# A change to a kernel

A Trainium2 kernel in raw Bass. Each change is traced through the code before it is run; then its result is given, and at the end why.

## The inputs

From the reference program:

~~~python
kernel_name = 'mk_recurrent_d1_jaxref_r4_f74a61'
~~~

The reference program's inputs, by name, type and shape:

~~~text
L0_attn_x: float32 [16, 512, 256]
L0_attn_W_down: float32 [256, 128]
L0_attn_b_down: float32 [128]
L0_attn_W_in: float32 [128, 512]
L0_attn_conv_w: float32 [256, 4]
L0_attn_conv_b: float32 [256]
L0_attn_W_x: float32 [256, 64]
L0_attn_W_dt: float32 [32, 256]
L0_attn_b_dt: float32 [256]
L0_attn_A_log: float32 [256, 16]
L0_attn_D_skip: float32 [256]
L0_attn_W_out: float32 [256, 128]
L0_attn_ln_g: float32 [128]
L0_attn_ln_b: float32 [128]
L0_attn_W_up: float32 [128, 256]
L0_attn_b_up: float32 [256]
L0_ffn_gate: float32 [256, 8]
L0_ffn_W1: float32 [8, 256, 512]
L0_ffn_b1: float32 [8, 512]
L0_ffn_W2: float32 [8, 512, 256]
L0_ffn_b2: float32 [8, 256]
~~~

## The kernel

This version passes the check below. Parts that the changes do not touch are left out, as marked.

~~~python
from contextlib import ExitStack
import concourse.bass as bass
from concourse import mybir
ALU = mybir.AluOpType
ACT = mybir.ActivationFunctionType
AX = mybir.AxisListType
F32 = mybir.dt.float32
BF16 = mybir.dt.bfloat16
I32 = mybir.dt.int32
U32 = mybir.dt.uint32
P = 128
NSEQ, L, D = 16, 512, 256
TT = L // P
KD = D // P
BD = 128
DIN = 256
NH = DIN // P
NST = 16
TAPS = 4
DTR = 32
E, HID = 8, 512
KH = HID // P
TOP_K = 2
EPS = 1e-5
PAIRS = NST // 2
TOKENS = NSEQ * L
UNIT = 8
NU = TOKENS // (UNIT * P)
RING = 4
ROW = D + 2
SLOTS = 512
ST = SLOTS // P
REGION = TOKENS + SLOTS
NO_TOKEN = float(1 << 20)
TILE_PAIRS = 6
TILES = 3 * (2 * TILE_PAIRS + 1)
assert TILES >= (TOP_K * TOKENS + E * (SLOTS - 1)) // SLOTS
NT = TILES + 1
FRONT = ["V0", "V1", "Z0", "Z1", "X", "D0", "D1"]
BACK = ["M", "MT", "S0", "S1"]
JOB_AT = {(5, 0): "V0", (5, 1): "V1", (6, 0): "M", (6, 1): "Z0", (7, 0): "Z1", (8, 1): "X", (9, 0): "MT",
          (9, 1): "S0", (10, 0): "D0", (10, 1): "S1", (11, 0): "D1"}
STATES = 8
PAIR_LAG, SUM_LAG = 4, 5
LAST_SUM = 2 * (PAIRS - 1) + SUM_LAG - NST
TILE_JOBS = ["h0", "h1", "h2", "h3", "T0", "T1", "o0", "o1"]
def tile_jobs(q, n):
    m = q * NST + n
    return [(x // 8, TILE_JOBS[x % 8]) for x in range(3 * m // 2, 3 * (m + 1) // 2)]
MIXED = 4
MIX_AT = {}
for d in range(NSEQ):
    start = 4 + 4 * (d // 2)
    for stage, after in (("weigh", d % 2), ("silu", 2), ("product", 3 + d % 2), ("sum", 4 + d % 2)):
        MIX_AT.setdefault((start + after, stage), []).append(d)
LAST_STEP = 2 * NST
def scatters(q, n):
    found = []
    for m in range(2 * NST):
        for t, job in tile_jobs(0, m):
            if job[0] == "o" and min(m + 1, 2 * NST - 1) == q * NST + n:
                found.append((t, int(job[1])))
    return found
def build(nc, x, W_down, b_down, W_in, conv_w, conv_b, W_x, W_dt, b_dt, A_log, D_skip, W_out, ln_g, ln_b,
          W_up, b_up, gate, W1, b1, W2, b2, out, slots_dram, f_dram, s_dram):
    with ExitStack() as ctx:
        def sb(name, shape, dt=F32):
            return ctx.enter_context(nc.sbuf_tensor(name, shape, dt))
        def ps(name):
            return ctx.enter_context(nc.psum_tensor(name, [P, 512], F32))
        def sem(name):
            return ctx.enter_context(nc.semaphore(name))
# ... lines 73 to 94 left out
        ident = sb("ident", [P, P])
        before = sb("before", [P, P])
# ... lines 97 to 106 left out
        state = sb("state", [P, STATES, NH, L])
        c_wide = sb("c_wide", [P, 2, L])
        shared = sb("shared", [P, 11792])
        def part(*shape, of=shared):
            nonlocal taken
            size = 1
            for k in shape:
                size *= k
            flat = of[:, taken:taken + size]
            taken += size
            names = "abcd"[:len(shape)]
            if len(shape) == 1:
                return flat
            return flat.rearrange(f"p ({' '.join(names)}) -> p {' '.join(names)}",
                                  **{k: v for k, v in list(zip(names, shape))[1:]})
# ... lines 122 to 143 left out
        s_rows.append(part(TT, D, of=early))
# ... lines 145 to 208 left out
        pY = [ps("pY0"), ps("pY1")]
# ... lines 210 to 260 left out
        negabs_ready = sem("negabs_ready")
        dt_exp = sem("dt_exp")
        dt_ln = sem("dt_ln")
        onep_ready = sem("onep_ready")
        dt_rest = sem("dt_rest")
        dt_ready = sem("dt_ready")
        u_ready = sem("u_ready")
        b_wide_ready = sem("b_wide_ready")
        c_wide_ready = sem("c_wide_ready")
        c_copied = sem("c_copied")
        decay_ready = sem("decay_ready")
        drive_ready = sem("drive_ready")
        rows_loaded0 = sem("rows_loaded0")
        rows_loaded1 = sem("rows_loaded1")
        bc_mid_ready = sem("bc_mid_ready")
        scanned = sem("scanned")
        seen_ready = sem("seen_ready")
        paired = sem("paired")
        summed = sem("summed")
        y_read = sem("y_read")
        gated = sem("gated")
        m_stats_step = sem("m_stats_step")
        m_rstd_step = sem("m_rstd_step")
        mn_ready = sem("mn_ready")
        s_ready = sem("s_ready")
        s_stored = sem("s_stored")
        tile_loaded0 = sem("tile_loaded0")
        tile_loaded1 = sem("tile_loaded1")
        ffn_filled = sem("ffn_filled")
        ffn_free0 = sem("ffn_free0")
        ffn_free1 = sem("ffn_free1")
        b1_step = sem("b1_step")
        b1_tile_ready = sem("b1_tile_ready")
        index_step = sem("index_step")
        index_ready = sem("index_ready")
        y_ready = sem("y_ready")
        y_scattered0 = sem("y_scattered0")
# ... lines 298 to 328 left out
        def front_count(f, job):
            return f * len(FRONT) + FRONT.index(job) + 1
        def back_count(b, job):
            return b * len(BACK) + BACK.index(job) + 1
        def tile_pos(i, job):
            return 2 + i * len(TILE_JOBS) + TILE_JOBS.index(job) + 1
        def tile_of(k, q, t):
            return 6 * k + 3 * q + t, (q + t) % 2, 3 * k + (3 * q + t) // 2
        def later(s, n, back=4):
            return n >= back or not isinstance(s, int) or s > 0
        x_units = x.rearrange("s l d -> (s l) d").rearrange("(u c p) d -> u p c d", p=P, c=UNIT)
# ... lines 340 to 343 left out
        def column(v, n):
            return v.rearrange("(c p) -> p c", p=P) if n > 1 else v.rearrange("(p c) -> p c", c=1)
# ... lines 346 to 368 left out
        def _(sp):
            def load_unit(u):
                if u >= RING:
                    sp.wait_ge(r_scattered[u % RING], 16 * 2 * UNIT * (u // RING))
                sp.dma_start(rows[u % RING][:, :, 0:D], x_units[u]).then_inc(x_loaded[u % RING], 16)
            def tile_place(i):
                row = sp.value_load(tile_table[0:1, 0, bass.ds(i, 1)], min_val=0, max_val=E * REGION)
                return row, sp.value_load(tile_table[0:1, 1, bass.ds(i, 1)], min_val=0, max_val=E - 1)
            def load_rows(row, buf):
                sp.dma_start(slot_rows[buf], slots_dram[bass.ds(row, SLOTS), :].rearrange(
                    "(c p) w -> p c w", p=P)).then_inc(rows_loaded[buf], 16)
            def load_first(e, buf):
                sp.dma_start(w1[buf], W1[bass.ds(e, 1)].rearrange("o (k p) h -> p (o k) h", p=P)).then_inc(
                    tile_loaded[buf], 16)
            def load_second(e, buf):
                sp.dma_start(w2[buf], W2[bass.ds(e, 1)].rearrange("o (k p) d -> p (o k) d", p=P)).then_inc(
                    tile_loaded[buf], 16)
                sp.dma_start(b2_wide[buf], b2[bass.ds(e, 1)].rearrange("o d -> (o d)").partition_broadcast(P)).then_inc(
                    tile_loaded[buf], 16)
            def next_tile(i, buf, rows_only=False):
                sp.wait_ge(index_ready, i - 1)
                sp.wait_ge(ffn_free[1], 4 * i - 5)
                sp.sem_inc(sp_passed, 1)
                row, e = tile_place(i)
                load_rows(row, buf)
                if rows_only:
                    return
                load_first(e, buf)
                sp.wait_ge(y_ready, i - 1)
                sp.sem_inc(sp_passed, 1)
                load_second(e, buf)
            def store_s(b):
                sp.wait_ge(s_ready, b + 1)
                sp.dma_start(s_seqs[b], s_out[:, :, :]).then_inc(s_stored, 16)
            def load_mix(d):
                sp.dma_start(f_rows[d % MIXED], f_seqs[d]).then_inc(mf_loaded[d % MIXED], 16)
                if d < NSEQ - 1:
                    sp.wait_ge(s_stored, 16 * (d + 2))
                    sp.dma_start(s_rows[d % MIXED], s_seqs[d]).then_inc(msx_loaded[d % MIXED], 16)
            def load_x(d):
                if d >= MIXED:
                    sp.wait_ge(m_stored[d % MIXED], 16 * (d // MIXED))
                sp.dma_start(x_rows[d % MIXED], x_seqs[d]).then_inc(msx_loaded[d % MIXED], 16)
            def store_mix(d):
                sp.wait_ge(m_out, d + 1)
                sp.dma_start(out_seqs[d], x_rows[d % MIXED]).then_inc(m_stored[d % MIXED], 16)
# ... lines 415 to 469 left out
        def _(pe):
            mm = nc.tensor.matmul
            turn_banks = [pB[0], pB[1], pC, pY[0]]
            def turn_unit(u, j):
                pe.wait_ge(r_xn, u + 1)
                for k in range(KD):
                    for half in range(2):
                        bank = turn_banks[2 * k + half]
                        for c in range(4):
                            last = nc.tensor.transpose(bank[:, c * P:(c + 1) * P],
                                                       rows[j][:, 4 * half + c, k * P:(k + 1) * P], ident[:, :])
                        last.then_inc(r_turned, 1)
            def project_unit(u, j):
                pe.wait_ge(r_turn_read, 4 * u + 4)
                for c in range(UNIT):
                    for k in range(KD):
                        last = mm(pY[1][:, c * E:(c + 1) * E], xnT[j % 2][:, k, c * P:(c + 1) * P], w_gate[:, k, :],
                                  start=(k == 0), stop=(k == KD - 1))
                last.then_inc(r_logits, 1)
                if not isinstance(u, int) or u > 0:
                    pe.wait_ge(r_h_read, 2 * u)
                for half in range(2):
                    for k in range(KD):
                        last = mm(pF[half][:, :], w_down[:, k, :], xnT[j % 2][:, k, half * L:(half + 1) * L],
                                  start=(k == 0), stop=(k == KD - 1))
                    last.then_inc(r_h, 1)
            def place_unit(u, j):
                pe.wait_ge(r_mask, u + 1)
                picks = mask[:, j % 2, :, :]
                mm(pM[:, 0:UNIT * E], before[:, :], picks.rearrange("p c e -> p (c e)"), start=True, stop=True)
                mm(pM[:, UNIT * E:2 * UNIT * E], ones[:, :], picks.rearrange("p c e -> p e c"),
                   start=True, stop=True).then_inc(r_place, 1)
            def spread(s, q, n):
                g = s * NST + n
                if n == 0:
                    pe.wait_ge(split_step, 2 * (s + 1))
                    pe.wait_ge(bc_shifted, 2 * (s + 1))
                if later(s, n, 2):
                    pe.wait_ge(drive_ready, g - 1)
                mm(pB[n % 2][:, :], select[:, n, :], bc[:, q, :], start=True, stop=True).then_inc(b_wide_ready, 1)
                if later(s, n, 1):
                    pe.wait_ge(c_copied, g)
                mm(pC[:, :], select[:, NST + n, :], bc[:, q, :], start=True, stop=True).then_inc(c_wide_ready, 1)
            def add_up(s, pair):
                pe.wait_ge(paired, s * PAIRS + pair + 1)
                if pair == 0 and later(s, 0):
                    pe.wait_ge(y_read, s)
                for half in range(NH):
                    last = mm(pY[half][:, :], ident[:, :], state[:, 2 * pair % STATES, half, :],
                              start=(pair == 0), stop=(pair == PAIRS - 1), skip_group_check=True)
                last.then_inc(summed, 1)
            def add_up_at(s, n, first=False):
                if (n - SUM_LAG) % 2 == 0 and (n >= SUM_LAG or not first):
                    add_up(s if n >= SUM_LAG else s - 1, (n - SUM_LAG) // 2 % PAIRS)
            def front_job(f, q, job, back_done):
                if job != FRONT[0] or later(f, 0):
                    pe.wait_ge(front_drained, front_count(f, job) - 1)
                if back_done is not None:
                    pe.wait_ge(back_drained, back_done)
                i = int(job[1]) if len(job) > 1 else 0
                if job[0] == "V":
                    for t in range(TAPS):
                        last = mm(pM[:, :], w_conv[:, t, i * P:(i + 1) * P], h_all[:, f, t:t + L],
                                  start=(t == 0), stop=(t == TAPS - 1))
                elif job[0] == "Z":
                    last = mm(pM[:, :], w_in[:, DIN + i * P:DIN + (i + 1) * P], h_all[:, f, TAPS - 1:],
                              start=True, stop=True)
                elif job == "X":
                    pe.wait_ge(silu_done, f + 1)
                    for k in range(NH):
                        last = mm(pM[0:64, :], w_x[:, k, :], xz[:, q, k, :], start=(k == 0), stop=(k == NH - 1))
                else:
                    last = mm(pM[:, :], w_dt[32:64, i * P:(i + 1) * P], xdbl[32:64, :], start=True, stop=True)
                last.then_inc(front_filled, 1)
            def back_job(b, job, front_done):
                pe.wait_ge(front_drained, front_done)
                if job != BACK[0]:
                    pe.wait_ge(back_drained, back_count(b, job) - 1)
                if job == "M":
                    pe.wait_ge(gated, b + 1)
                    for c in range(TT):
                        for k in range(NH):
                            last = mm(pM[:, c * BD:(c + 1) * BD], skip[:, k, c * P:(c + 1) * P], w_out[:, k, :],
                                      start=(k == 0), stop=(k == NH - 1))
                elif job == "MT":
                    pe.wait_ge(mn_ready, b + 1)
                    for c in range(TT):
                        last = nc.tensor.transpose(pM[:, c * P:(c + 1) * P], m_sb[:, c, :], ident[:, :])
                else:
                    for c in range(2):
                        t = 2 * int(job[1]) + c
                        last = mm(pM[:, c * D:(c + 1) * D], mnT[:, t * P:(t + 1) * P], w_up_g[:, :],
                                  start=True, stop=True)
                last.then_inc(back_filled, 1)
            def turn_slots(buf):
                for k in range(KD):
                    for c in range(ST):
                        yield k, pF[k][:, c * P:(c + 1) * P], slot_rows[buf][:, c, k * P:(k + 1) * P]
            def expert_job(k, q, t, job):
                i, buf, done = tile_of(k, q, t)
                at = TILE_JOBS.index(job)
                bank, part_no = pF[at % 2], int(job[1])
                pe.wait_ge(ffn_free[at % 2], 1 + 4 * i + at // 2)
                if job == "h0":
                    pe.wait_ge(ffn_free[1], 1 + 4 * i)
                if job == "o0":
                    pe.wait_ge(ffn_free[1], 1 + 4 * i + 2)
                if job[0] == "h":
                    if job == "h0":
                        pe.wait_ge(tile_loaded[buf], 48 * (done + 1))
                    for kk in range(KD):
                        last = mm(bank[:, :], w1[buf][:, kk, part_no * P:(part_no + 1) * P], slotT[:, kk, :],
                                  start=(kk == 0), stop=(kk == KD - 1))
                elif job[0] == "T":
                    pe.wait_ge(rows_loaded[1 - buf], 16 * (done + 1 + buf))
                    for kk, dst, src in turn_slots(1 - buf):
                        if kk == part_no:
                            last = nc.tensor.transpose(dst, src, ident[:, :])
                else:
                    for c in range(2):
                        row_tile = 2 * part_no + c
                        for kk in range(KH):
                            last = mm(bank[:, c * D:(c + 1) * D], hT[:, kk, row_tile * P:(row_tile + 1) * P],
                                      w2[buf][:, kk, :], start=(kk == 0), stop=(kk == KH - 1))
                last.then_inc(ffn_filled, 1)
            def sequence(s, q, k=None, first=False, last=False):
                f_done, b_done = (s + 1) * len(FRONT), None
                def shared_bank_job(n, when):
                    nonlocal f_done, b_done
                    job = JOB_AT.get((n, when))
                    if job in FRONT and not last:
                        front_job(s + 1, 1 - q, job, b_done)
                        f_done = front_count(s + 1, job)
                    if job in BACK and not first:
                        back_job(s - 1, job, f_done)
                        b_done = back_count(s - 1, job)
                for n in range(NST):
                    spread(s, q, n)
                    add_up_at(s, n, first)
                    shared_bank_job(n, 0)
                    for t, job in tile_jobs(1 - q, n) if k is not None else []:
                        expert_job(k, 1 - q, t % 3, job)
                    shared_bank_job(n, 1)
            pe.wait_ge(dve_consts, 4)
            pe.wait_ge(taps_diag, TAPS * NH)
            for t in range(TAPS):
                for half in range(NH):
                    at = (t % 2) * DIN + half * P
                    last = mm(pF[t // 2][:, at:at + P], ones[:, :], tap_diag[:, t, half, :], start=True, stop=True)
                last.then_inc(taps_wide, 1)
            pe.wait_ge(lnb_wide, 1)
            pe.wait_ge(w_ready, n_small)
            mm(pM[:, 0:D], ln_b_wide[:, :], w_up[:, :], start=True, stop=True).then_inc(lnb_up, 1)
            pe.wait_ge(w_made, TAPS + 2)
            pe.wait_ge(consts_ready, n_consts)
            turn_unit(0, 0)
            project_unit(0, 0)
            def route_lap(lap, last=False):
                for j in range(RING):
                    u = lap * RING + j
                    place_unit(u, j)
                    if not last or j < RING - 1:
                        turn_unit(u + 1, (j + 1) % RING)
                        project_unit(u + 1, (j + 1) % RING)
            with pe.Fori(0, NU // RING - 1) as lap:
                route_lap(lap)
            route_lap(NU // RING - 1, last=True)
            pe.wait_ge(r_place_read, NU)
            pe.wait_ge(r_h_read, 2 * NU)
            for job in FRONT:
                front_job(0, 0, job, None)
            sequence(0, 0, first=True)
            pe.wait_ge(rows_loaded[0], 16)
            for k, dst, src in turn_slots(0):
                ins = nc.tensor.transpose(dst, src, ident[:, :])
                if dst is not None and k == 0:
                    last0 = ins
            last0.then_inc(ffn_filled, 1)
            ins.then_inc(ffn_filled, 1)
            with pe.Fori(0, TILE_PAIRS) as k:
                sequence(2 * k + 1, 1, k)
                sequence(2 * k + 2, 0, k)
            sequence(NSEQ - 3, 1, TILE_PAIRS)
            sequence(NSEQ - 2, 0)
            sequence(NSEQ - 1, 1, last=True)
            for pair in range((NST - SUM_LAG + 1) // 2, PAIRS):
                add_up(NSEQ - 1, pair)
            for job in BACK:
                back_job(NSEQ - 1, job, NSEQ * len(FRONT))
        @block.scalar
        def _(act):
            act_fn, copy = nc.scalar.activation, nc.scalar.copy
            def rstd(count, step, stats, mv, log, dst):
                act.wait_ge(stats, 2 * count)
                act_fn(log, mv[:, :, 1], ACT.Ln, bias=eps_c[:, :]).then_inc(step, 1)
                act.wait_ge(step, 2 * count - 1)
                act_fn(dst, log, ACT.Exp, scale=-0.5).then_inc(step, 1)
            def unit_rstd(u):
                rstd(u + 1, r_rstd, r_stats, ln_mv, ln_log[:, :], ln_rstd[:, :])
            def drain_turned(u, j):
                for k in range(KD):
                    for half in range(2):
                        act.wait_ge(r_turned, 4 * u + 2 * k + half + 1)
                        copy(xnT[j % 2][:, k, half * L:(half + 1) * L], [pB[0], pB[1], pC, pY[0]][2 * k + half][:, :]
                             ).then_inc(r_turn_read, 1)
            def drain_bottleneck(u):
                for half in range(2):
                    act.wait_ge(r_h, 2 * u + half + 1)
                    act.sem_inc(act_passed, 1)
                    act_fn(h_all[:, 2 * u + half, TAPS - 1:], pF[half][:, :], ACT.Identity,
                           bias=b_down_c[:, :]).then_inc(r_h_read, 1)
            def unit_exp(u):
                act.wait_ge(r_step, 12 * u + 3)
                act_fn(lexp[:, :, :], lexp[:, :, :], ACT.Exp).then_inc(r_exp, 1)
            def c_copy(s, n):
                g = s * NST + n
                act.wait_ge(c_wide_ready, g + 1)
                if later(s, n, 2):
                    act.wait_ge(seen_ready, g - 1)
                copy(c_wide[:, n % 2, :], pC[:, :]).then_inc(c_copied, 1)
            def decays(s, q, n):
                g = s * NST + n
                if n == 0:
                    act.wait_ge(dt_ready, s + 1)
                if later(s, n, 2):
                    act.wait_ge(scanned, g - 1)
                for half in range(NH):
                    last = act_fn(decay[:, n % 2, half, 1:], dt[:, q, half, 1:], ACT.Exp,
                                  scale=a_neg[:, half, n:n + 1])
                last.then_inc(decay_ready, 1)
            def drain_slots(i, job):
                part_no = int(job[1])
                act.wait_ge(ffn_filled, tile_pos(i - 1, job) if not isinstance(i, int) or i > 0 else part_no + 1)
                copy(slotT[:, part_no, :], pF[part_no][:, :]).then_inc(ffn_free[part_no], 1)
            def expert_drain(k, q, t, job):
                i, buf, done = tile_of(k, q, t)
                part_no = int(job[1])
                if job[0] == "h":
                    at = TILE_JOBS.index(job)
                    act.wait_ge(ffn_filled, tile_pos(i, job))
                    if job == "h0":
                        act.wait_ge(b1_tile_ready, i + 1)
                    act_fn(hT[:, part_no, :], pF[at % 2][:, :], ACT.Relu,
                           bias=b1_tile[:, buf, part_no:part_no + 1]).then_inc(ffn_free[at % 2], 1)
                elif job[0] == "T":
                    drain_slots(i + 1, job)
# ... lines 716 to 733 left out
            def silu_front(f, q):
                act.wait_ge(front_drained, front_count(f, "Z1"))
                act_fn(xz[:, q, :, :], xz[:, q, :, :], ACT.Silu).then_inc(silu_done, 1)
            def middle_part(f):
                act.wait_ge(split_step, 2 * f + 1)
                copy(bc_mid[:, :], bc_rest[:, :]).then_inc(bc_mid_ready, 1)
            def shift_parts(f, q):
                act.wait_ge(split_step, 2 * f + 2)
                copy(bc[32:64, q, :], bc_mid[:, :]).then_inc(bc_shifted, 1)
                copy(bc[64:96, q, :], bc_rest[:, :]).then_inc(bc_shifted, 1)
            def dt_exps(f, q):
                act.wait_ge(negabs_ready, f + 1)
                act_fn(u_sb[:, q, :, :], dt_m[:, :, :], ACT.Exp).then_inc(dt_exp, 1)
                act.wait_ge(dt_exp, f + 1)
                act_fn(dt[:, q, :, :], u_sb[:, q, :, :], ACT.Ln, bias=1.0).then_inc(dt_ln, 1)
            def back_copy(b, job):
                act.wait_ge(back_filled, back_count(b, job))
                src = pM[:, :].rearrange("p (c m) -> p c m", c=TT) if job == "M" else pM[:, :]
                copy(m_sb if job == "M" else mnT, src).then_inc(back_drained, 1)
            def front_step(f, q, n, when):
                if JOB_AT.get((n, when)) in FRONT:
                    front_drain(f, q, JOB_AT[n, when])
                if (n, when) == (7, 0):
                    silu_front(f, q)
                if (n, when) == (10, 1):
                    middle_part(f)
                if (n, when) == (12, 0):
                    shift_parts(f, q)
                    dt_exps(f, q)
            def back_step(b, n, when):
                if JOB_AT.get((n, when)) in ("M", "MT"):
                    back_copy(b, JOB_AT[n, when])
                if (n, when) == (7, 1):
                    rstd(b + 1, m_rstd_step, m_stats_step, m_mv, m_log[:, :], m_rstd[:, :])
            def sequence(s, q, k=None, first=False, last=False):
                for n in range(NST):
                    c_copy(s, n)
                    decays(s, q, n)
                    for when in range(2):
                        if not last:
                            front_step(s + 1, 1 - q, n, when)
                        if not first:
                            back_step(s - 1, n, when)
                        for t, job in tile_jobs(1 - q, n) if k is not None and when == 0 else []:
                            expert_drain(k, 1 - q, t % 3, job)
                    if isinstance(s, int) and s >= NSEQ - 2:
                        mix_step((s - NSEQ + 2) * NST + n)
            def mix_step(step):
                for d in MIX_AT.get((step, "silu"), []):
                    act.wait_ge(m_added, d + 1)
                    both = f_rows[d % MIXED]
                    act_fn(both[:, :, 0:D], both[:, :, 0:D], ACT.Silu).then_inc(m_silu, 1)
# ... lines 786 to 792 left out
            drain_turned(0, 0)
            def route_lap(lap, last=False):
                for j in range(RING):
                    u = lap * RING + j
                    unit_exp(u)
                    there_is_next = not last or j < RING - 1
                    if there_is_next:
                        unit_rstd(u + 1)
                    drain_bottleneck(u)
                    if there_is_next:
                        drain_turned(u + 1, (j + 1) % RING)
# ... lines 804 to 824 left out
        def _(dve):
            tt, ts, stt = nc.vector.tensor_tensor, nc.vector.tensor_scalar, nc.vector.scalar_tensor_tensor
            reduce, vcopy = nc.vector.tensor_reduce, nc.vector.tensor_copy
            def statistics(count, step, n, src, stats, mv):
                for c in range(n):
                    last = nc.vector.bn_stats(stats[:, c, :], src(c))
                last.then_inc(step, 1)
                dve.wait_ge(step, 2 * count - 1)
                dve.sem_inc(dve_passed, 1)
                for c in range(n):
                    last = nc.vector.bn_aggr(mv[:, c, :], stats[:, c, :])
                last.then_inc(step, 1)
                dve.wait_ge(step, 2 * count)
            def measure_unit(u, j, laps):
                dve.wait_ge(x_loaded[j], 16 * (laps + 1))
                statistics(u + 1, r_stats, UNIT, lambda c: rows[j][:, c, 0:D], ln_stats, ln_mv)
            def normalise_unit(u, j):
                dve.wait_ge(r_rstd, 2 * (u + 1))
                for c in range(UNIT):
                    last = ts(rows[j][:, c, 0:D], rows[j][:, c, 0:D], ln_mv[:, c, 0:1], ln_rstd[:, c:c + 1],
                              ALU.subtract, ALU.mult)
                last.then_inc(r_xn, 1)
            def wide(v):
                return v.unsqueeze(2).broadcast_to([P, UNIT, E])
# ... lines 849 to 851 left out
                def step(ins):
                    nonlocal count
                    ins.then_inc(r_step, 1)
                    count = count + 1
                    dve.wait_ge(r_step, count)
# ... lines 857 to 877 left out
            def weigh_unit(u, j):
                count = 15 * u
                def step2(ins):
                    nonlocal count
                    ins.then_inc(r_step2, 1)
                    count = count + 1
                    dve.wait_ge(r_step2, count)
# ... lines 885 to 908 left out
                step2(vcopy(rows[j][:, :, D], token2))
                step2(ts(token2, token2, float(2 * UNIT * P), None, ALU.add))
                step2(reduce(rows[j][:, :, D + 1], e_hi[:, :, :], AX.X, ALU.add))
                step2(reduce(gate_hi[:, bass.ds(u * UNIT, UNIT)], w_hi[:, :, :], AX.X, ALU.add))
                step2(reduce(gate_lo[:, bass.ds(u * UNIT, UNIT)], w_lo[:, :, :], AX.X, ALU.add))
                dve.sem_inc(r_slots, 1)
            def make_table():
                count = 0
                def step(ins):
                    nonlocal count
                    ins.then_inc(table_step, 1)
                    count += 1
                    dve.wait_ge(table_step, count)
                def tiles_by(v):
                    return v.unsqueeze(1).broadcast_to([P, NT, E])
                step(tt(counts[:, :], next_slot[:, :], list_start, ALU.subtract))
                step(tt(over_mark[:, :, :], counts[:, :].unsqueeze(2).broadcast_to([P, E, 16]),
                        tile_marks.unsqueeze(1).broadcast_to([P, E, 16]), ALU.is_gt))
                step(reduce(tiles_in[:, :], over_mark[:, :, :], AX.X, ALU.add))
                step(nc.vector.tensor_tensor_scan(tiles_end[:, :], ones[:, 0:E], tiles_in[:, :], 0.0,
                                                  ALU.mult, ALU.add))
                step(tt(past[:, :, :], tile_no.unsqueeze(2).broadcast_to([P, NT, E]), tiles_by(tiles_end[:, :]),
                        ALU.is_ge))
                step(reduce(tile_expert[:, :], past[:, :, :], AX.X, ALU.add))
                step(tt(past[:, :, :], past[:, :, :], tiles_by(tiles_end[:, :]), ALU.mult))
                step(reduce(tile_first[:, :], past[:, :, :], AX.X, ALU.max))
                step(tt(tile_row[:, :], tile_no, tile_first[:, :], ALU.subtract))
                step(ts(tile_row[:, :], tile_row[:, :], float(SLOTS), None, ALU.mult))
                step(stt(tile_row[:, :], tile_expert[:, :], float(REGION), tile_row[:, :], ALU.mult, ALU.add))
                step(ts(tile_table[:, 0, :], tile_row[:, :], float(E * REGION), None, ALU.min))
                step(ts(tile_expert[:, :], tile_expert[:, :], float(E - 1), None, ALU.min))
                step(vcopy(tile_table[:, 1, :], tile_expert[:, :]))
                step(vcopy(list_end[:, :], next_slot[:, :]))
                dve.sem_inc(table_ready, 1)
            def pair_up(s, pair):
                dve.wait_ge(seen_ready, s * NST + 2 * pair + 2)
                a = 2 * pair % STATES
                tt(state[:, a, :, :], state[:, a, :, :], state[:, a + 1, :, :], ALU.add).then_inc(paired, 1)
            def pair_up_at(s, n, first=False):
                if (n - PAIR_LAG) % 2 == 0 and (n >= PAIR_LAG or not first):
                    pair_up(s if n >= PAIR_LAG else s - 1, (n - PAIR_LAG) // 2 % PAIRS)
            def scan(s, q, n):
                g = s * NST + n
                dve.wait_ge(b_wide_ready, g + 1)
                if n == 0:
                    dve.wait_ge(u_ready, s + 1)
                if later(s, n, STATES):
                    pairs_used = s * PAIRS + n // 2 - STATES // 2 + 1
                    dve.wait_ge(summed if n % 2 == 0 else paired, pairs_used)
                tt(state[:, n % STATES, :, :], u_sb[:, q, :, :],
                   pB[n % 2][:, :].unsqueeze(1).broadcast_to([P, NH, L]), ALU.mult).then_inc(drive_ready, 1)
                dve.wait_ge(drive_ready, g + 1)
                dve.wait_ge(decay_ready, g + 1)
                place = state[:, n % STATES, :, :].rearrange("p h t -> p (h t)")
                nc.vector.tensor_tensor_scan(place, decay[:, n % 2, :, :].rearrange("p h t -> p (h t)"), place,
                                             0.0, ALU.mult, ALU.add).then_inc(scanned, 1)
            def pick_bias(i, buf):
                dve.wait_ge(b1_ready, 16)
                ts(expert_is[:, :], expert_no, tile_expert[:, bass.ds(i, 1)], None, ALU.is_equal).then_inc(b1_step, 1)
                dve.wait_ge(b1_step, 2 * i + 1)
                tt(b1_pick[:, :, :], b1_c[:, :, :].rearrange("p e c -> p c e"),
                   expert_is[:, :].unsqueeze(1).broadcast_to([P, KH, E]), ALU.mult).then_inc(b1_step, 1)
                dve.wait_ge(b1_step, 2 * i + 2)
                reduce(b1_tile[:, buf, :], b1_pick[:, :, :], AX.X, ALU.add).then_inc(b1_tile_ready, 1)
            def expert_drain(k, q, t, job):
                i, buf, done = tile_of(k, q, t)
                if job == "T0":
# ... lines 976 to 979 left out
                    dve.wait_ge(index_step, i + 1)
                    tt(y_index[:, buf, :], slot_rows[buf][:, :, D], is_high[:, :], ALU.add).then_inc(index_ready, 1)
                    pick_bias(i + 1, 1 - buf)
                if job[0] != "o":
                    return
                at, part_no = TILE_JOBS.index(job), int(job[1])
                if job == "o0":
                    dve.wait_ge(tile_loaded[buf], 48 * (done + 1))
                dve.wait_ge(ffn_filled, tile_pos(i, job))
                tt(y_rows[buf][:, 2 * part_no:2 * part_no + 2, :], pF[at % 2][:, :].rearrange("p (c d) -> p c d", c=2),
                   b2_wide[buf].unsqueeze(1).broadcast_to([P, 2, D]), ALU.add).then_inc(ffn_free[at % 2], 1)
                if job == "o1":
                    dve.wait_ge(ffn_free[1], 1 + 4 * i + at // 2 + 1)
                    dve.wait_ge(ffn_free[0], 1 + 4 * i + at // 2 + 1)
                    dve.sem_inc(y_ready, 1)
            def front_step(f, q, n, when):
                if (n, when) == (11, 1):
                    dve.wait_ge(front_drained, front_count(f, "D1"))
                    if later(f, 0):
                        dve.wait_ge(u_ready, f)
                    stt(dt_m[:, :, :], dt_v[:, :, :], -1.0, dt_v[:, :, :], ALU.mult, ALU.min).then_inc(
                        negabs_ready, 1)
                if (n, when) == (12, 1):
                    dve.wait_ge(dt_exp, f + 1)
                    ts(dt_m[:, :, :], u_sb[:, q, :, :], 1.0, 1.0, ALU.add, ALU.subtract).then_inc(onep_ready, 1)
                if (n, when) == (14, 0):
                    dve.wait_ge(dt_rest, 2 * (f + 1))
                    stt(dt[:, q, :, :], dt_v[:, :, :], 0.0, dt_m[:, :, :], ALU.max, ALU.add).then_inc(dt_ready, 1)
            def skip_term(b, qb):
                dve.wait_ge(summed, PAIRS * (b + 1))
                for half in range(NH):
                    last = stt(skip[:, half, :], xz[:, qb, half, :], d_skip_c[:, half:half + 1],
                               pY[half][:, :], ALU.mult, ALU.add)
                last.then_inc(y_read, 1)
            def back_step(b, n, when):
                if (n, when) == (7, 0):
                    dve.wait_ge(back_drained, back_count(b, "M"))
                    statistics(b + 1, m_stats_step, TT, lambda c: m_sb[:, c, :], m_stats, m_mv)
                if (n, when) == (8, 0):
                    dve.wait_ge(m_rstd_step, 2 * (b + 1))
                    for c in range(TT):
                        last = ts(m_sb[:, c, :], m_sb[:, c, :], m_mv[:, c, 0:1], m_rstd[:, c:c + 1],
                                  ALU.subtract, ALU.mult)
                    last.then_inc(mn_ready, 1)
                job = JOB_AT.get((n, when))
                if job in ("S0", "S1"):
                    j = int(job[1])
                    if j == 0:
                        dve.wait_ge(s_stored, 16 * (b + 1))
                    dve.wait_ge(back_filled, back_count(b, job))
                    tt(s_out[:, 2 * j:2 * j + 2, :], pM[:, :].rearrange("p (c d) -> p c d", c=2),
                       up_const[:, :].unsqueeze(1).broadcast_to([P, 2, D]), ALU.add).then_inc(back_drained, 1)
                    if j == 1:
                        dve.wait_ge(back_drained, back_count(b, "S1"))
                        dve.sem_inc(s_ready, 1)
            def sequence(s, q, k=None, first=False, last=False):
                for n in range(NST):
                    pair_up_at(s, n, first)
                    scan(s, q, n)
                    if n == LAST_SUM and not first:
                        skip_term(s - 1, 1 - q)
                    for when in range(2):
                        if not last:
                            front_step(s + 1, 1 - q, n, when)
                        if not first:
                            back_step(s - 1, n, when)
                        for t, job in tile_jobs(1 - q, n) if k is not None and when == 0 else []:
                            expert_drain(k, 1 - q, t % 3, job)
                    if isinstance(s, int) and s >= NSEQ - 2:
                        mix_step((s - NSEQ + 2) * NST + n)
            def mix_step(step):
                for d in MIX_AT.get((step, "weigh"), []):
                    both = f_rows[d % MIXED]
                    dve.wait_ge(mf_loaded[d % MIXED], 16 * (d // MIXED + 1))
                    for c in range(TT):
                        last = ts(both[:, c, 0:D], both[:, c, 0:D], gate_lo[:, d * TT + c:d * TT + c + 1], None,
                                  ALU.mult)
                    last.then_inc(m_weighted, 1)
                    dve.wait_ge(m_weighted, d + 1)
                    for c in range(TT):
                        last = stt(both[:, c, 0:D], both[:, c, D:], gate_hi[:, d * TT + c:d * TT + c + 1],
                                   both[:, c, 0:D], ALU.mult, ALU.add)
                    last.then_inc(m_added, 1)
                for d in MIX_AT.get((step, "sum"), []):
                    dve.wait_ge(m_mixed, d + 1)
                    tt(x_rows[d % MIXED], s_rows[d % MIXED], x_rows[d % MIXED], ALU.add).then_inc(m_out, 1)
            nc.vector.memset(ones[:, :], 1.0).then_inc(dve_consts, 1)
            nc.vector.memset(eps_c[:, :], EPS).then_inc(dve_consts, 1)
# ... lines 1068 to 1073 left out
            for t in range(TAPS):
                for half in range(NH):
                    ts(tap_diag[:, t, half, :], ident[:, :], conv_w_c[:, half, t:t + 1], None, ALU.mult).then_inc(
                        taps_diag, 1)
            ts(ln_b_wide[:, :], ones[:, :], ln_b_c[:, :], None, ALU.mult).then_inc(lnb_wide, 1)
# ... lines 1079 to 1082 left out
            dve.wait_ge(lnb_up, 1)
            tt(up_const[:, :], up_const[:, :], pM[:, 0:D], ALU.add).then_inc(w_made, 1)
            ts(w_up_g[:, :], w_up[:, :], ln_g_c[:, :], None, ALU.mult).then_inc(w_made, 1)
            dve.wait_ge(w_made, TAPS + 2)
# ... lines 1087 to 1096 left out
            normalise_unit(0, 0)
            def route_lap(lap, last=False):
                for j in range(RING):
                    u = lap * RING + j
                    there_is_next = not last or j < RING - 1
                    if there_is_next:
                        measure_unit(u + 1, (j + 1) % RING, lap + (j + 1) // RING)
                    choose_unit(u, j)
                    if there_is_next:
                        normalise_unit(u + 1, (j + 1) % RING)
                    weigh_unit(u, j)
            with dve.Fori(0, NU // RING - 1) as lap:
                route_lap(lap)
            route_lap(NU // RING - 1, last=True)
            make_table()
            for n in range(NST):
                for when in range(2):
                    front_step(0, 0, n, when)
            sequence(0, 0, first=True)
            pick_bias(0, 0)
            with dve.Fori(0, TILE_PAIRS) as k:
                sequence(2 * k + 1, 1, k)
                sequence(2 * k + 2, 0, k)
            sequence(NSEQ - 3, 1, TILE_PAIRS)
            sequence(NSEQ - 2, 0)
            sequence(NSEQ - 1, 1, last=True)
            for pair in range((NST - PAIR_LAG + 1) // 2, PAIRS):
                pair_up(NSEQ - 1, pair)
            skip_term(NSEQ - 1, 1)
            for step in range(LAST_STEP, LAST_STEP + 4):
                mix_step(step)
            for n in range(NST):
                for when in range(2):
                    back_step(NSEQ - 1, n, when)
            mix_step(LAST_STEP + 4)
            mix_step(LAST_STEP + 5)
        @block.gpsimd
        def _(pool):
            tt, copy = nc.gpsimd.tensor_tensor, nc.gpsimd.tensor_copy
            def scatter_unit(u, j):
                pool.wait_ge(r_slots, u + 1)
                pool.sem_inc(pool_passed, 1)
                for c in range(UNIT):
                    for index in (slot_lo, slot_hi):
                        nc.gpsimd.indirect_dma_start(
                            slots_dram, bass.IndirectOffsetOnAxis(ap=index[:, j, c:c + 1], axis=0),
                            rows[j][:, c, :], None).then_inc(r_scattered[j], 16)
            def scatter_tile(k, q, t, half):
                i, buf, done = tile_of(k, q, t)
                pool.wait_ge(index_ready, i + 1)
                pool.wait_ge(ffn_free[half], 1 + 4 * i + 4)
                pool.sem_inc(pool_passed, 1)
                for c in range(2 * half, 2 * half + 2):
                    nc.gpsimd.indirect_dma_start(
                        f_dram, bass.IndirectOffsetOnAxis(ap=y_index[:, buf, c:c + 1], axis=0),
                        y_rows[buf][:, c, :], None, bounds_check=2 * TOKENS - 1,
                        oob_is_err=False).then_inc(y_scattered[buf], 16)
            def see(s, n):
                g = s * NST + n
                pool.wait_ge(scanned, g + 1)
                pool.wait_ge(c_copied, g + 1)
                tt(state[:, n % STATES, :, :], state[:, n % STATES, :, :],
                   c_wide[:, n % 2, :].unsqueeze(1).broadcast_to([P, NH, L]), ALU.mult).then_inc(seen_ready, 1)
            def front_step(f, q, n):
                if n == 9:
# ... lines 1162 to 1166 left out
                if n == 13:
# ... lines 1168 to 1170 left out
                    pool.wait_ge(dt_ln, f + 1)
                    tt(dt_m[:, :, :], dt_m[:, :, :], dt[:, q, :, :], ALU.add).then_inc(dt_rest, 1)
                if n == 14:
                    pool.wait_ge(dt_ready, f + 1)
                    pool.wait_ge(silu_done, f + 1)
                    tt(u_sb[:, q, :, :], dt[:, q, :, :], xz[:, q, 0:NH, :], ALU.mult).then_inc(u_ready, 1)
            def gate_y(b, qb):
                pool.wait_ge(y_read, b + 1)
                tt(skip[:, :, :], skip[:, :, :], xz[:, qb, NH:, :], ALU.mult).then_inc(gated, 1)
            def mix_step(step):
                for d in MIX_AT.get((step, "product"), []):
                    pool.wait_ge(m_silu, d + 1)
                    rounds = d // MIXED
                    block_out = s_rows[d % MIXED] if d < NSEQ - 1 else s_out[:, :, :]
                    pool.wait_ge(msx_loaded[d % MIXED], 32 * rounds + (32 if d < NSEQ - 1 else 16))
                    if d == NSEQ - 1:
                        pool.wait_ge(s_ready, NSEQ)
                    tt(s_rows[d % MIXED], block_out, f_rows[d % MIXED][:, :, 0:D], ALU.mult).then_inc(m_mixed, 1)
            def sequence(s, q, k=None, first=False, last=False, tiles_before=0):
                for n in range(NST):
                    see(s, n)
                    if n == LAST_SUM and not first:
                        gate_y(s - 1, 1 - q)
                    if not last:
                        front_step(s + 1, 1 - q, n)
                    for t, half in scatters(1 - q, n):
                        if k is not None or t < tiles_before:
                            scatter_tile(TILE_PAIRS if k is None else k, t // 3, t % 3, half)
                    if isinstance(s, int) and s >= NSEQ - 2:
                        mix_step((s - NSEQ + 2) * NST + n)
            nc.gpsimd.memset(ident[:, :], 0.0).then_inc(pool_memset, 1)
            nc.gpsimd.memset(before[:, :], 1.0).then_inc(pool_memset, 1)
            nc.gpsimd.memset(select[:, :, :], 0.0).then_inc(pool_memset, 1)
# ... lines 1204 to 1245 left out
_INS = ["L0_attn_x", "L0_attn_W_down", "L0_attn_b_down", "L0_attn_W_in", "L0_attn_conv_w", "L0_attn_conv_b",
# ... lines 1247 to 1249 left out
def kernel(**inputs):
# ... lines 1251 to 1256 left out
    for name in _INS:
        a = _np.ascontiguousarray(inputs[name])
        arrays[f"in_{name}_dram"] = a
        args.append(nc.dram_tensor(f"in_{name}_dram", a.shape, _mybir.dt.from_np(a.dtype), kind="ExternalInput").ap())
    args.append(nc.dram_tensor("out_0_dram", (NSEQ, L, D), _mybir.dt.from_np(_np.dtype("float32")),
                               kind="ExternalOutput").ap())
    f32 = _mybir.dt.from_np(_np.dtype("float32"))
    args.append(nc.dram_tensor("slots_dram", (E * REGION + SLOTS, ROW), f32).ap())
    args.append(nc.dram_tensor("f_dram", (TOP_K * TOKENS, D), f32).ap())
    args.append(nc.dram_tensor("s_dram", (TOKENS, D), f32).ap())
# ... lines 1267 to 1270 left out
~~~

## The check

Each version is built for the chip and then run in the instruction-level simulator with its race detector on. The run must end, and the outputs must be finite and agree with the reference within bounds. A version can fail by a data race, a semaphore race, a deadlock, NaN or inf, wrong values, a read of memory that it has not written, or a refusal by the build. The simulator fills memory that was never written with NaN and refuses most reads of bytes that still belong to an earlier tile.

## Change 1, to the kernel above

~~~diff
--- before.py
+++ after.py
@@ -41,8 +41,22 @@
 JOB_AT = {(5, 0): "V0", (5, 1): "V1", (6, 0): "M", (6, 1): "Z0", (7, 0): "Z1", (8, 1): "X", (9, 0): "MT",
           (9, 1): "S0", (10, 0): "D0", (10, 1): "S1", (11, 0): "D1"}
 STATES = 8
-PAIR_LAG, SUM_LAG = 4, 5
-LAST_SUM = 2 * (PAIRS - 1) + SUM_LAG - NST
+LAST_SUM = 4
+def together(s):
+    return 1 if isinstance(s, int) and s >= NSEQ - 2 else 4
+def sums_before(s):
+    per_sequence = NST // 4
+    return per_sequence * s if not isinstance(s, int) else sum(NST // together(b) for b in range(s))
+def groups_at(s, n, lag):
+    due = []
+    for b, m in ((s, n), (s - 1, n + NST)):
+        size = together(b)
+        if (m - lag[size]) % size == 0 and 0 <= (m - lag[size]) // size < NST // size:
+            if not isinstance(b, int) or b >= 0:
+                due.append((b, (m - lag[size]) // size))
+    return due
+SUM_LAG = {4: 8, 1: 4}
+FOUR_LAG = {4: 6, 1: -1}
 TILE_JOBS = ["h0", "h1", "h2", "h3", "T0", "T1", "o0", "o1"]
 def tile_jobs(q, n):
     m = q * NST + n
@@ -276,6 +290,7 @@
         scanned = sem("scanned")
         seen_ready = sem("seen_ready")
         paired = sem("paired")
+        foured = sem("foured")
         summed = sem("summed")
         y_read = sem("y_read")
         gated = sem("gated")
@@ -510,17 +525,18 @@
                 if later(s, n, 1):
                     pe.wait_ge(c_copied, g)
                 mm(pC[:, :], select[:, NST + n, :], bc[:, q, :], start=True, stop=True).then_inc(c_wide_ready, 1)
-            def add_up(s, pair):
-                pe.wait_ge(paired, s * PAIRS + pair + 1)
-                if pair == 0 and later(s, 0):
+            def add_up(s, group):
+                size = together(s)
+                if size == 4:
+                    pe.wait_ge(foured, s * (NST // 4) + group + 1)
+                else:
+                    pe.wait_ge(seen_ready, s * NST + group + 1)
+                if group == 0 and later(s, 0):
                     pe.wait_ge(y_read, s)
                 for half in range(NH):
-                    last = mm(pY[half][:, :], ident[:, :], state[:, 2 * pair % STATES, half, :],
-                              start=(pair == 0), stop=(pair == PAIRS - 1), skip_group_check=True)
+                    last = mm(pY[half][:, :], ident[:, :], state[:, (group * size + size - 1) % STATES, half, :],
+                              start=(group == 0), stop=(group == NST // size - 1), skip_group_check=True)
                 last.then_inc(summed, 1)
-            def add_up_at(s, n, first=False):
-                if (n - SUM_LAG) % 2 == 0 and (n >= SUM_LAG or not first):
-                    add_up(s if n >= SUM_LAG else s - 1, (n - SUM_LAG) // 2 % PAIRS)
             def front_job(f, q, job, back_done):
                 if job != FRONT[0] or later(f, 0):
                     pe.wait_ge(front_drained, front_count(f, job) - 1)
@@ -605,7 +621,8 @@
                         b_done = back_count(s - 1, job)
                 for n in range(NST):
                     spread(s, q, n)
-                    add_up_at(s, n, first)
+                    for b, group in groups_at(s, n, SUM_LAG):
+                        add_up(b, group)
                     shared_bank_job(n, 0)
                     for t, job in tile_jobs(1 - q, n) if k is not None else []:
                         expert_job(k, 1 - q, t % 3, job)
@@ -652,8 +669,10 @@
             sequence(NSEQ - 3, 1, TILE_PAIRS)
             sequence(NSEQ - 2, 0)
             sequence(NSEQ - 1, 1, last=True)
-            for pair in range((NST - SUM_LAG + 1) // 2, PAIRS):
-                add_up(NSEQ - 1, pair)
+            for n in range(LAST_SUM + 1):
+                for b, group in groups_at(NSEQ, n, SUM_LAG):
+                    if b < NSEQ:
+                        add_up(b, group)
             for job in BACK:
                 back_job(NSEQ - 1, job, NSEQ * len(FRONT))
         @block.scalar
@@ -940,21 +959,37 @@
                 step(vcopy(tile_table[:, 1, :], tile_expert[:, :]))
                 step(vcopy(list_end[:, :], next_slot[:, :]))
                 dve.sem_inc(table_ready, 1)
-            def pair_up(s, pair):
-                dve.wait_ge(seen_ready, s * NST + 2 * pair + 2)
-                a = 2 * pair % STATES
-                tt(state[:, a, :, :], state[:, a, :, :], state[:, a + 1, :, :], ALU.add).then_inc(paired, 1)
-            def pair_up_at(s, n, first=False):
-                if (n - PAIR_LAG) % 2 == 0 and (n >= PAIR_LAG or not first):
-                    pair_up(s if n >= PAIR_LAG else s - 1, (n - PAIR_LAG) // 2 % PAIRS)
+            def add_pair(s, group, pair):
+                a = 4 * group % STATES + 2 * pair
+                dve.wait_ge(seen_ready, s * NST + 4 * group + 2 * pair + 2)
+                tt(state[:, a + 1, :, :], state[:, a, :, :], state[:, a + 1, :, :], ALU.add).then_inc(paired, 1)
+            def add_four(s, group):
+                a = 4 * group % STATES
+                dve.wait_ge(paired, s * PAIRS + 2 * group + 2)
+                tt(state[:, a + 3, :, :], state[:, a + 1, :, :], state[:, a + 3, :, :], ALU.add).then_inc(foured, 1)
+            def add_states_at(s, n):
+                for pair in range(2):
+                    for b, group in groups_at(s, n, {4: 4 + 2 * pair, 1: -1}):
+                        if together(b) == 4:
+                            add_pair(b, group, pair)
+                for b, group in groups_at(s, n, FOUR_LAG):
+                    if together(b) == 4:
+                        add_four(b, group)
             def scan(s, q, n):
                 g = s * NST + n
                 dve.wait_ge(b_wide_ready, g + 1)
                 if n == 0:
                     dve.wait_ge(u_ready, s + 1)
                 if later(s, n, STATES):
-                    pairs_used = s * PAIRS + n // 2 - STATES // 2 + 1
-                    dve.wait_ge(summed if n % 2 == 0 else paired, pairs_used)
+                    b, m = (s, n - STATES) if n >= STATES else (s - 1, n - STATES + NST)
+                    if together(b) == 1:
+                        dve.wait_ge(summed, sums_before(b) + m + 1)
+                    elif m % 4 == 3:
+                        dve.wait_ge(summed, sums_before(b) + m // 4 + 1)
+                    elif m % 4 == 1:
+                        dve.wait_ge(foured, b * (NST // 4) + m // 4 + 1)
+                    else:
+                        dve.wait_ge(paired, b * PAIRS + m // 2 + 1)
                 tt(state[:, n % STATES, :, :], u_sb[:, q, :, :],
                    pB[n % 2][:, :].unsqueeze(1).broadcast_to([P, NH, L]), ALU.mult).then_inc(drive_ready, 1)
                 dve.wait_ge(drive_ready, g + 1)
@@ -1006,7 +1041,7 @@
                     dve.wait_ge(dt_rest, 2 * (f + 1))
                     stt(dt[:, q, :, :], dt_v[:, :, :], 0.0, dt_m[:, :, :], ALU.max, ALU.add).then_inc(dt_ready, 1)
             def skip_term(b, qb):
-                dve.wait_ge(summed, PAIRS * (b + 1))
+                dve.wait_ge(summed, sums_before(b + 1))
                 for half in range(NH):
                     last = stt(skip[:, half, :], xz[:, qb, half, :], d_skip_c[:, half:half + 1],
                                pY[half][:, :], ALU.mult, ALU.add)
@@ -1034,7 +1069,7 @@
                         dve.sem_inc(s_ready, 1)
             def sequence(s, q, k=None, first=False, last=False):
                 for n in range(NST):
-                    pair_up_at(s, n, first)
+                    add_states_at(s, n)
                     scan(s, q, n)
                     if n == LAST_SUM and not first:
                         skip_term(s - 1, 1 - q)
@@ -1120,8 +1155,6 @@
             sequence(NSEQ - 3, 1, TILE_PAIRS)
             sequence(NSEQ - 2, 0)
             sequence(NSEQ - 1, 1, last=True)
-            for pair in range((NST - PAIR_LAG + 1) // 2, PAIRS):
-                pair_up(NSEQ - 1, pair)
             skip_term(NSEQ - 1, 1)
             for step in range(LAST_STEP, LAST_STEP + 4):
                 mix_step(step)
~~~

### Trace

1. The hunks, in the diff's order.
   - Constants: `PAIR_LAG` is dropped. `LAST_SUM` becomes 4. `together`, `sums_before`, `groups_at` and the dicts `SUM_LAG` and `FOUR_LAG` are new.
   - A semaphore `foured` is added.
   - PE `add_up(s, group)`: waits `foured` or `seen_ready`, then `y_read`; reads `state[(group*size+size-1) % 8]`, writes `pY[0]`, `pY[1]`, increments `summed`.
   - PE `sequence`: loops over `groups_at(s, n, SUM_LAG)`. The PE tail loops over `groups_at(NSEQ, n, SUM_LAG)`.
   - DVE: `pair_up` gives way to `add_pair` (writes slot a+1, increments `paired`) and `add_four` (writes slot a+3, increments `foured`), scheduled by `add_states_at`.
   - DVE `scan`: the reuse wait is split by the slot's role.
   - DVE `skip_term`: the `summed` target is `sums_before(b + 1)`.
   - DVE `sequence` calls `add_states_at`, and the tail `pair_up` loop is removed.

2. Group sizes. `together(s)` gives 1 only for int s of 14 or 15. Sequence 0, the symbolic s of the `Fori` (1 to 12) and 13 give 4. So `summed` rises by 4 per sequence for 0 to 13, then by 16 for 14 and for 15. `sums_before(14)` is 56, `sums_before(15)` is 72, and symbolic s gives 4*s, which agrees.

3. Schedule of size-4 sums on the PE. With lag 8, `(m - 8) % 4 == 0` yields group 0 at n=8, group 1 at n=12, group 2 at m=16 (n=0 of the next sequence) and group 3 at m=20 (n=4). For s=0, b=-1 is an int below 0 and is dropped.

4. Schedule of the adds on DVE. Pair 0 of group 0 comes at n=4, pair 1 at n=6, and the four at n=6 after both. Group 1 follows at 8 and 10, group 2 at 12 and 14, group 3 at m=16 and 18, which are n=0 and n=2. For size 1 the lag -1 entries are filtered by `if together(b) == 4`. `paired` therefore counts up in pair order. `add_four(s, group)` waits `s * PAIRS + 2 * group + 2`, which covers both pairs it reads. Does an add read a product not yet written? `add_pair` waits `seen_ready` for `4 * group + 2 * pair + 2`, the second slot of its pair. That is covered.

5. Slot reuse in `scan` for a size-4 sequence. At n=8 (m=0) the wait is `paired` 8s+1, incremented at n=4. At n=9 (m=1) it is `foured` 4s+1, from n=6. At n=10 (m=2) it is `paired` 8s+2, from n=6. At n=11 (m=3) it is `summed` 4s+1, and the PE issues that group at n=8. Each target names the last reader of its slot: slot a by the first add, a+1 by the four, a+2 by the second add, a+3 by the matmul. Across the sequence boundary, n=3 (m=11) needs group 2, issued at n=0, and n=7 (m=15) needs group 3, issued at n=4; n=5 (m=13) needs the fourth `foured`, from n=2. All these increments are issued ahead of their waits, so slot reuse is ordered.

6. `skip_term` in steady state, for s from 1 to 13. DVE reaches it at n=4 and waits `summed` for 4*(b+1). The PE issues group 3 of b at its n=4, right after `spread(s, q, 4)`. That sum waits only `foured`, incremented at DVE n=2. Group 0 of s, with `pe.wait_ge(y_read, s)`, is not issued until n=8, four steps after the skip term that feeds `y_read`. No cycle arises there.

7. The change of size, s=14, on the PE at n=4. `groups_at` iterates `for b, m in ((s, n), (s - 1, n + NST)):`, current sequence first.
   - (14, 4): size 1, lag 4, `(4-4) // 1 = 0`, so (14, 0) is appended.
   - (13, 20): size 4, lag 8, `(20-8) // 4 = 3`, so (13, 3) is appended.

   The list is [(14, 0), (13, 3)], and `for b, group in groups_at(s, n, SUM_LAG): add_up(b, group)` takes it in that order.

8. What does `add_up(14, 0)` wait on? Its first wait is `seen_ready` for 14*16+1, which the Pool meets at n=0. Then `group == 0 and later(s, 0)`: s is the int 14, above 0, so `pe.wait_ge(y_read, s)` asks for 14. `y_read` is incremented once per `skip_term`, by `last.then_inc(y_read, 1)`. Reaching 14 takes the skip terms of sequences 0 to 13.

9. Can the skip term of 13 have run? It is called in DVE `sequence(14, 0)` at n=4 and begins `dve.wait_ge(summed, sums_before(b + 1))` with b=13, a wait for 56. Before this point the PE has issued 4*13 = 52 sums for sequences 0 to 12, plus groups 0, 1 and 2 of sequence 13 (the last at n=0 of s=14), making 55. The 56th is (13, 3), standing behind (14, 0) on the same PE instruction stream. The PE holds for `y_read` 14, and DVE holds for `summed` 56. No other printed line increments either semaphore. The cycle is closed whatever the timing, because each engine has its own program and a blocked wait is not passed by the instructions written after it.

10. Does either engine stall earlier in s=14? DVE `scan(14, 0..4)` has b=13 and m=8 to 12. The `summed` wait occurs at n=3 (m=11): `sums_before(13)` + 3 = 55, met by the sum at n=0. `spread(14, 0, 4)` waits `drive_ready` and `c_copied`, both reached. So both engines arrive at the waits of steps 8 and 9.

11. The remaining places. At s=15, size 1 for both: groups 12 to 15 of 14 come at n=0 to 3, before (15, 0) at n=4, so that order would hold. `skip_term(14)` waits 72, which is 56+16. The tail yields (15, 12) to (15, 15), with b=16 filtered by `if b < NSEQ`. The new `tt` operands are float32 SBUF slices of `state` on DVE, of the kind the old `pair_up` used. Parts of `front_step` and `front_drain` are left out, but they carry neither `summed` nor `y_read` in the printed lines and cannot supply the missing sum ahead of its own issue.

12. Weighing. Sequences 0 to 13 show no misordered slot reuse in steps 4 to 6, so no race is expected first. The one fault found is certain on every schedule: at s=14, n=4 the PE waits for the skip term of sequence 13 before issuing the last sum that the skip term needs. The forecast is a deadlock.

Verdict before the run: it deadlocks (chance of passing: 3 in 100).

### Result

The version deadlocked.

~~~text
DeadlockException: Deadlock detected!
simulate(): machine quiescent with 51 timeline(s) still parked — deadlock:
  core 0 I-2396: parked on SemWait { wait: SyncWait { sync_type: semaphore, id: 169, ant_name: Some("y_read"), wait_mode: sem_ge_imm, wait_value: Some(14), wait_reg: None }, receive_overhead_ns: 29 }
  core 0 I-3839: parked on SemWait { wait: SyncWait { sync_type: semaphore, id: 157, ant_name: Some("c_wide_ready"), wait_mode: sem_ge_imm, wait_value: Some(230), wait_reg: None }, receive_overhead_ns: 4 }
  core 0 I-6075: parked on SemWait { wait: SyncWait { sync_type: semaphore, id: 168, ant_name: Some("summed"), wait_mode: sem_ge_imm, wait_value: Some(56), wait_reg: None }, receive_overhead_ns: 7 }
[cut]
~~~

## Trying a fix

Steps 7 to 9 found it: `y_read` 14 is the PE in `add_up(14, 0)`, `summed` 56 is DVE in `skip_term(13)`, and `c_wide_ready` 230 is ScalarE awaiting `spread(14, 14 % 2, 5)`. The message is cut. `groups_at` must list the older sequence first, which serves every caller.

~~~diff
--- before.py
+++ after.py
@@ -50,5 +50,5 @@
 def groups_at(s, n, lag):
     due = []
-    for b, m in ((s, n), (s - 1, n + NST)):
+    for b, m in ((s - 1, n + NST), (s, n)):
         size = together(b)
         if (m - lag[size]) % size == 0 and 0 <= (m - lag[size]) // size < NST // size:
~~~

At s=14, n=4 the PE now issues (13, 3), whose `foured` 56 comes from DVE n=2. `summed` reaches 56, the skip term raises `y_read` to 14, and (14, 0) follows. No other step lists two groups that run, so counts stay. The hidden risk is the `xz` overwrite by the V drains: group 0 at n=8 no longer holds V0 behind `y_read`, and the drain's waits are left out. Thirteen sequences without a reported race make that less likely. Chance of passing: 84 in 100.

The patched version passed the check.

The pass confirms the cause; the patched version was not run on a chip. The message names no engines, and `gate_y(13, 1)` on the Pool waits for `y_read` 14 too. I-2396 is numbered below ScalarE's I-3839, and the PE's block is written before ScalarE's and the Pool's after it, which points to the PE. The one-line reorder cures the fault and gives up no part of the change. "must" in the cause is too strong: by the code a size-1 entry of 5 in `SUM_LAG` also breaks this cycle (not run). The forecast's "`xz` overwrite by the V drains" guessed at left-out lines; the run reported no race there.

## Why change 1 failed

The code gives the rule: each engine runs its block in written order, so a wait must not stand ahead of work on the same engine that it needs, directly or through another engine. Before the change, `add_up_at` issued at most one pair per step, the old sequence's last at n=3 and the new one's first at n=5. A chip would hang too: per the Trainium skill, page "Trainium Architecture — The Big Picture", engines have separate instruction streams and synchronise only through semaphores.

The trace in hindsight. The forecast of a deadlock was right. Steps 7 to 9 decided it, and they recount correctly. Step 10, that both engines reach those waits, is borne out by the parked waits for `y_read` 14 and `summed` 56. The "only" in step 2 overlooks `together(16)`, which is also 1; the PE tail evaluates it before `if b < NSEQ` drops that entry. Step 11 says that the hidden parts of `front_step` and `front_drain` cannot supply the missing sum; that is about lines that are not printed (of `front_drain` the whole definition is left out, not only parts), and the two parked waits bear it out. The failing run stopped before s=15, but the patched version ran through it and passed. No second fault showed.

To carry over. When a schedule changes group size or lag part-way through, list around the switch the items from the old and new sequence in the order in which the engine issues them, and check that the old one's last item is issued before the new one's first wait that depends on it.
